# A change to a kernel

A Trainium2 kernel in Tile for eight cores. Each change is traced through the code before it is run; then its result is given, and at the end why.

## The inputs

From the reference program:

~~~python
kernel_name = 'mk_decoder_preln_d1_seqx_r4_4657a9'
~~~

The reference program's inputs, by name, type and shape, before any split over the cores:

~~~text
x: bfloat16 [8, 256, 512]
ctx_2048: bfloat16 [8, 256, 512]
L0_attn_in_proj_w: bfloat16 [10272, 512]
L0_attn_conv_w: bfloat16 [6144, 1, 4]
L0_attn_conv_b: bfloat16 [6144]
L0_attn_dt_bias: bfloat16 [32]
L0_attn_A_log: bfloat16 [32]
L0_attn_D: bfloat16 [32]
L0_attn_norm_w: bfloat16 [4096]
L0_attn_out_proj_w: bfloat16 [512, 4096]
L0_ffn_gate_up_proj: bfloat16 [4, 512, 1024]
L0_ffn_down_proj: bfloat16 [4, 512, 512]
~~~

## The kernel

This version passes the check below.

~~~python
import numpy as np
from contextlib import ExitStack
import concourse.bass as bass
import concourse.tile as tile
from concourse import mybir
ALL = ("core_a", "core_b", "hbm")
F32 = mybir.dt.float32
BF = mybir.dt.bfloat16
ACT = mybir.ActivationFunctionType
OP = mybir.AluOpType
AX = mybir.AxisListType
def input_shard_spec():
    return {"x": (ALL, None, None), "ctx_2048": (ALL, None, None)}
def _consts():
    ident = np.eye(128, dtype=np.float32)
    U = np.triu(np.ones((128, 128), np.float32))
    am = np.zeros((128, 128), np.float32)
    bm = np.zeros((128, 128), np.float32)
    for k in range(32):
        for i in range(4):
            am[96 + k, 4 * k + i] = 2.0 ** (30 * i)
            bm[96 + k, 4 * k + i] = -(2.0 ** (-14 - 30 * i))
        bm[96 + k, : 4 * k] = -(2.0**20)
    P = np.zeros((128, 128), np.float32)
    for tok in range(128):
        P[tok, (tok % 4) * 32 + tok // 4] = 1
    sel = np.zeros((128, 32), np.float32)
    for k in range(96):
        sel[k, k % 32] = 1
    bo = np.kron(np.eye(4), np.ones((32, 32))).astype(np.float32)
    mm = np.zeros((128, 4, 4), np.float32)
    for i in range(80):
        if i % 64 < 16:
            mm[i, (i % 64) // 4, i % 4] = 1
    return np.concatenate([ident, U, np.ones((128, 128), np.float32), bm, P, sel, bo, mm.reshape(128, 16), am], 1)
def kernel(tc, ins, outs):
    nc = tc.nc
    out = outs[0]
    x, ctx = ins["x"], ins["ctx_2048"]
    w_in, conv_w, conv_b = ins["L0_attn_in_proj_w"], ins["L0_attn_conv_w"], ins["L0_attn_conv_b"]
    w_out = ins["L0_attn_out_proj_w"]
    gup, dwn = ins["L0_ffn_gate_up_proj"], ins["L0_ffn_down_proj"]
    cnp = _consts()
    CW = cnp.shape[1]
    cd = nc.inline_tensor(cnp.astype(mybir.dt.np(BF)), name="kconst")
    V, S, G, T = nc.vector, nc.scalar, nc.gpsimd, nc.tensor
    with ExitStack() as st:
        cp = st.enter_context(tc.sbuf_pool(name="const", bufs=1))
        ps = st.enter_context(tc.psum_pool(name="ps", bufs=1))
        def bank(tag, bufs, shape, dt=F32, name=None):
            return ps.tile(shape, dt, name=name or tag, tag=tag, bufs=bufs)
        ET = mybir.EngineType
        st.enter_context(tc.manual_schedule(engines={ET.SP, ET.PE, ET.DVE, ET.Activation, ET.Pool}))
        def load_w(r0, R):
            w = wp.tile([128, 4, R], BF, name="w%d" % R, tag="w%d" % R, bufs=(1 if R == 32 else NW))
            nc.sync.dma_start_transpose(out=w[:], in_=w_in[r0 : r0 + R, :])
            return w
        NW = 8
        x_sb = cp.tile([128, 2, 512], BF, name="x_sb")
        S.dma_start(out=x_sb[:], in_=x[0].rearrange("(t p) e -> p t e", p=128))
        cst = cp.tile([128, CW], BF, name="cst")
        S.dma_start(out=cst[:], in_=cd[:, :])
        prm = cp.tile([48, 768], BF, name="prm")
        G.memset(prm[:, 640:768], 0.0)
        rows = cp.tile([128, 96], BF, name="rows")
        ctx_sb = cp.tile([128, 2, 512], BF, name="ctx_sb")
        wk = st.enter_context(tc.sbuf_pool(name="wk", bufs=1))
        wp = st.enter_context(tc.sbuf_pool(name="wst", bufs=1))
        wdt = load_w(10240, 32)
        nc.sync.dma_start(out=prm[:, 0:512], in_=conv_w.rearrange("(j p) o k -> j (p o k)", p=128))
        nc.sync.dma_start(out=prm[:, 512:640], in_=conv_b.rearrange("(j p) -> j p", p=128))
        nc.sync.dma_start(out=prm[0:32, 640:768], in_=ins["L0_attn_norm_w"].rearrange("(j p) -> j p", p=128))
        wbc = [load_w(8192, 512)]
        for i, n in enumerate(["L0_attn_dt_bias", "L0_attn_A_log", "L0_attn_D"]):
            nc.sync.dma_start(out=rows[:, 32 * i : 32 * i + 32], in_=ins[n][:].partition_broadcast(128))
        wbc += [load_w(8192 + 512 * i, 512) for i in range(1, 4)]
        wX, wZ, Wo = [], [], []
        for i in range(8):
            wX.append(load_w(4096 + 512 * i, 512))
            wZ.append(load_w(512 * i, 512))
            if i in (0, 2, 4, 7):
                j = min(i // 2, 3)
                wo = wp.tile([128, 8, 512], BF, name="wo", tag="wo", bufs=3)
                Wo.append(wo)
                nc.sync.dma_start_transpose(out=wo[:], in_=w_out[:, 1024 * j : 1024 * j + 1024])
            if i == 1:
                nc.sync.dma_start(out=ctx_sb[:], in_=ctx[0].rearrange("(t p) e -> p t e", p=128))
        gu, dn = [], []
        for hf in range(2):
            for e in range(4):
                w = wp.tile([128, 4, 512], BF, name="wgu", tag="w512", bufs=NW)
                nc.sync.dma_start(out=w[:], in_=gup[e].rearrange("(k p) f -> p k f", p=128)[:, :, 512 * hf : 512 * hf + 512])
                gu.append(w)
        for q in range(2):
            w = wp.tile([128, 8, 512], BF, name="wo", tag="wo", bufs=3)
            for e in range(2):
                nc.sync.dma_start(out=w[:, 4 * e : 4 * e + 4, :], in_=dwn[2 * q + e].rearrange("(k p) f -> p k f", p=128))
                dn.append(w[:, 4 * e : 4 * e + 4, :])
        ident = cst[:, 0:128]
        Ub = cst[:, 128:384]
        ones_bf = cst[:, 256:384]
        bmask = cst[:, 384:512]
        perm = cst[:, 512:640]
        sel = cst[:, 640:672]
        bones = cst[:, 672:800]
        mm = cst[:, 800:816].rearrange("p (j m) -> p j m", j=4)
        amask = cst[:, 816:944]
        S.preload_act_table_set("natural_log_exp_and_others")
        mhalf = cp.tile([128, 2], F32, name="mhalf")
        V.memset(mhalf[:], -0.5)
        xnT = cp.tile([128, 4, 256], BF, name="xnT")
        prT = cp.tile([128, 6, 48], F32, name="prT")
        ndt = cp.tile([128, 2, 32], F32, name="ndt")
        c96 = cp.tile([128, 384], BF, name="c96")
        selm = cp.tile([128, 32, 128], BF, name="selm")
        ctxT = cp.tile([128, 4, 8, 33], BF, name="ctxT")
        cA = [[cp.tile([128, 512], BF, name="cA%d%d" % (t, u)) for u in range(2)] for t in range(2)]
        qz = [cp.tile([128, 512], BF, name="qz%d" % hh) for hh in range(8)]
        mxr = cp.tile([128, 2, 128], BF, name="mxr")
        kmx = cp.tile([128, 2], F32, name="kmx")
        P = [cp.tile([128, 4, 512], BF, name="P%d" % i) for i in range(2)]
        rf = cp.tile([128, 96], F32, name="rf")
        x1 = [cp.tile([128, 512], F32, name="x1_%d" % t) for t in range(2)]
        x2 = [cp.tile([128, 512], F32, name="x2_%d" % t) for t in range(2)]
        qn = [cp.tile([128, 512], BF, name="qn%d" % t) for t in range(2)]
        flag = cp.tile([1, 2], mybir.dt.int32, name="flag")
        GE = (ET.PE, ET.DVE)
        SC = float(1.0 / np.sqrt(np.float32(32.0)))
        pa = st.enter_context(tc.sbuf_pool(name="pa", bufs=1))
        BC = pa.tile([128, 16, 256], BF, name="BC")
        CBm = pa.tile([128, 8, 384], BF, name="CBm")
        def stats(src, mv, sp):
            stt = sp.tile([128, 6], F32, name="lnst", tag="lnst", bufs=2)
            V.bn_stats(stt[:], src)
            V.bn_aggr(mv, stt[:])
        def rsq(var, n, mul, eps, sp):
            tmp = sp.tile([128, n], F32, name="rst%d" % n, tag="rst%d" % n, bufs=2)
            rs = sp.tile([128, n], F32, name="rsv%d" % n, tag="rsv%d" % n, bufs=2)
            V.tensor_scalar(tmp[:], var, mul, eps, OP.mult, OP.add)
            G.tensor_tensor(rs[:], tmp[:], mhalf[:, 0:n], OP.pow)
            return rs
        zps = []
        for i in range(4):
            zp = pa.tile([128, 2, 260], BF, name="zp%d" % i)
            G.memset(zp[:, :, 0:4], 0.0)
            zps.append(zp)
        xn = pa.tile([128, 2, 512], BF, name="xn")
        mv = pa.tile([128, 2, 2], F32, name="l1mv")
        for t in range(2):
            stats(x_sb[:, t, :], mv[:, t, :], pa)
        rs = rsq(mv[:, :, 1], 2, 1.0, 1e-5, pa)
        Uf = pa.tile([128, 256], F32, name="Uf")
        V.tensor_copy(Uf[:], Ub)
        for t in range(2):
            V.tensor_scalar(xn[:, t, :], x_sb[:, t, :], mv[:, t, 0:1], rs[:, t : t + 1], OP.subtract, OP.mult)
        tpp = bank("b", 3, [128, 6, 48], BF)
        for k in range(4):
            T.transpose(tpp[:, k, :], prm[:, 0:512].rearrange("j (p k) -> j p k", k=4)[:, :, k], ident[0:48, 0:48])
        T.transpose(tpp[:, 4, :], prm[:, 512:640], ident[0:48, 0:48])
        T.transpose(tpp[:, 5, :], prm[:, 640:768], ident[0:48, 0:48])
        for t in range(2):
            tp = bank("c", 2, [128, 4, 128], BF)
            for k in range(4):
                T.transpose(tp[:, k, :], xn[:, t, 128 * k : 128 * k + 128], ident)
            if t == 0:
                V.tensor_copy(xnT[:, :, 0:128], tp[:])
            else:
                V.tensor_copy(xnT[:, :, 128:256], tp[:])
        V.tensor_copy(prT[:], tpp[:])
        V.tensor_copy(rf[:], rows[:])
        f = lambda n, sh: pa.tile(sh, F32, name=n, bufs=1)
        eA = f("eA", [128, 32])
        S.activation(eA[:], rf[:, 32:64], ACT.Exp)
        def diag(blk, n):
            dg = pa.tile([128, n, 128], BF, name="dg", tag="dg%d" % n, bufs=4)
            G.affine_select(out=dg[:], in_=prT[:, 0:n, blk : blk + 1].to_broadcast([128, n, 128]),
                            compare_op=OP.is_equal, fill=0.0, base=0, pattern=[[0, n], [-1, 128]], channel_multiplier=1)
            return dg
        def mk_DI(g):
            d = pa.tile([128, 4, 128], BF, name="DIg", tag="DIg", bufs=L + 1)
            for i in range(4):
                h = 4 * g + i
                G.affine_select(out=d[:, i, :], in_=rf[:, 64 + h : 65 + h].to_broadcast([128, 128]),
                                compare_op=OP.is_equal, fill=0.0, base=0, pattern=[[-1, 128]], channel_multiplier=1)
            return d
        def mk_sel(q):
            G.tensor_copy(selm[0:96, 8 * q : 8 * q + 8], sel[0:96, 8 * q : 8 * q + 8, None].to_broadcast([96, 8, 128]))
            G.tensor_copy(selm[96:128, 8 * q : 8 * q + 8], amask[96:128, None, :].to_broadcast([32, 8, 128]))
        dps = bank("c", 2, [128, 2, 32])
        for t in range(2):
            for k in range(4):
                T.matmul(dps[:, t, :], xnT[:, k, 128 * t : 128 * t + 128], wdt[:, k, :], start=(k == 0), stop=(k == 3))
        v = f("v", [128, 2, 32])
        V.tensor_tensor(v[:], dps[:], rf[:, None, 0:32].to_broadcast([128, 2, 32]), OP.add)
        av_ = f("av", [128, 2, 32])
        V.scalar_tensor_tensor(av_[:], v[:], -1.0, v[:], OP.mult, OP.max)
        ev = f("ev", [128, 2, 32])
        S.activation(ev[:], av_[:], ACT.Exp, scale=-1.0)
        lg = f("lg1", [128, 2, 32])
        S.activation(lg[:], ev[:], ACT.Ln, bias=1.0)
        dt_f = f("dtf", [128, 2, 32])
        V.scalar_tensor_tensor(dt_f[:], v[:], 0.0, lg[:], OP.max, OP.add)
        dcl = f("dcl", [128, 2, 32])
        V.tensor_scalar(dcl[:], dt_f[:], 1e-37, None, OP.max)
        ldt = f("ldt", [128, 2, 32])
        S.activation(ldt[:], dcl[:], ACT.Ln)
        a3 = f("a3", [128, 2, 3, 32])
        for t in range(2):
            V.scalar_tensor_tensor(a3[:, t], dt_f[:, t : t + 1, :].to_broadcast([128, 3, 32]), -1.0,
                                   eA[:, None, :].to_broadcast([128, 3, 32]), OP.mult, OP.mult)
        def cums():
            cc = bank("c", 2, [128, 2, 32])
            T.matmul(cc[:, 0, :], Uf[:, 0:128], a3[:, 0, 0, :], start=True, stop=True)
            T.matmul(cc[:, 1, :], Uf[:, 0:128], a3[:, 1, 0, :], start=True, stop=False)
            T.matmul(cc[:, 1, :], Uf[:, 128:256], a3[:, 0, 0, :], start=False, stop=True)
            cr = bank("c", 2, [96, 256])
            a3m = a3[:].rearrange("p t r h -> p t (r h)")
            T.matmul(cr[:], a3m[:, 0, :], Uf[:], start=True, stop=False)
            T.matmul(cr[:, 128:256], a3m[:, 1, :], Uf[:, 0:128], start=False, stop=True)
            V.tensor_tensor(ndt[:], ldt[:], cc[:], OP.subtract)
            H = pa.tile([96, 256], BF, name="cH", bufs=1)
            V.tensor_copy(H[:], cr[:])
            R1 = pa.tile([96, 256], F32, name="cR1", bufs=1)
            V.tensor_tensor(R1[:], cr[:], H[:], OP.subtract)
            V.tensor_copy(c96[0:32, 0:256], H[0:32, :])
            M1 = pa.tile([96, 256], BF, name="cM1", bufs=1)
            V.tensor_copy(M1[:], R1[:])
            V.tensor_tensor(R1[:], R1[:], M1[:], OP.subtract)
            V.tensor_copy(c96[32:64, 0:256], M1[32:64, :])
            V.tensor_copy(c96[64:96, 0:256], R1[64:96, :])
            V.tensor_copy(c96[0:96, 256:384], c96[0:96, 128:256])
        L = 4
        zi = [0]
        def proj(w, pr):
            p = bank("a", 3, [128, 2, 256])
            for b in range(2):
                c0 = (2 * pr + b) * 128
                for k in range(4):
                    T.matmul(p[:, b, :], w[:, k, c0 : c0 + 128], xnT[:, k, :], start=(k == 0), stop=(k == 3))
            return p
        def zpad(p):
            zp = zps[zi[0] % 4]
            zi[0] += 1
            S.copy(zp[:, :, 4:260], p[:])
            return zp
        def dconv(zp, blk0):
            acc = pa.tile([128, 2, 256], BF, name="cacc", tag="cacc", bufs=2)
            for b in range(2):
                blk = blk0 + b
                V.tensor_scalar(acc[:, b, :], zp[:, b, 4:260], prT[:, 3, blk : blk + 1], prT[:, 4, blk : blk + 1], OP.mult, OP.add)
            for k in (2, 1, 0):
                for b in range(2):
                    blk = blk0 + b
                    V.scalar_tensor_tensor(acc[:, b, :], zp[:, b, k + 1 : k + 257], prT[:, k, blk : blk + 1], acc[:, b, :], OP.mult, OP.add)
            return acc
        def bc_pe(i, zp, dgs):
            cv = bank("b", 3, [128, 2, 256])
            for b in range(2):
                for k in range(4):
                    T.matmul(cv[:, b, :], dgs[b][:, k, :], zp[:, b, k + 1 : k + 257], start=(k == 0), stop=(k == 3))
            return cv
        def bc_pe_silu(i, cv):
            for b in range(2):
                blk = 2 * i + b
                S.activation(BC[:, blk, :], cv[:, b, :], ACT.Silu, bias=prT[:, 4, 32 + blk : 33 + blk])
        def x_pe(zp, dgs):
            cv = bank("b", 3, [128, 2, 2, 128], name="xcv")
            for b in range(2):
                for t in range(2):
                    for k in range(4):
                        T.matmul(cv[:, t, b, :], zp[:, b, 128 * t + k + 1 : 128 * t + k + 129], dgs[b][:, k, :], start=(k == 0), stop=False)
                    T.matmul(cv[:, t, b, :], ones_bf, dgs[b][:, 4, :], start=False, stop=True)
            return cv
        def x_tr(acc):
            cv = bank("b", 3, [128, 2, 2, 128], BF, name="xtr")
            for b in range(2):
                for t in range(2):
                    T.transpose(cv[:, t, b, :], acc[:, b, 128 * t : 128 * t + 128], ident)
            return cv
        Xs, zs, Ds, Es, ys, hs = {}, {}, {}, {}, {}, {}
        def bc_exp(g, t):
            h0 = 4 * g
            E = Es[g, t] = pa.tile([128, 4, 128 + 128 * t], BF, name="E%d" % t, tag="E%d" % t, bufs=2)
            if t == 0:
                bc = bank("a", 3, [128, 4, 128])
                for i in range(4):
                    T.matmul(bc[:, i, :], selm[:, h0 + i, :], c96[:, 0:128], start=True, stop=True)
                for i in range(4):
                    S.activation(E[:, i, :], bc[:, i, :], ACT.Exp, bias=ndt[:, 0, h0 + i : h0 + i + 1])
                return
            for j in range(2):
                bc = bank("a", 3, [128, 2, 256])
                for i in range(2):
                    T.matmul(bc[:, i, :], selm[:, h0 + 2 * j + i, :], c96[:, 128:384], start=True, stop=True)
                for i in range(2):
                    h = h0 + 2 * j + i
                    for s in range(2):
                        S.activation(E[:, 2 * j + i, 128 * s : 128 * s + 128], bc[:, i, 128 * s : 128 * s + 128], ACT.Exp, bias=ndt[:, s, h : h + 1])
        def emul(g, t):
            E, g0 = Es[g, t], 4 * (g % 2)
            if t == 0:
                V.tensor_tensor(E[:], E[:], CBm[:, g0 : g0 + 4, 0:128], OP.mult)
                V.tensor_tensor(E[:], E[:], Ds[g][:], OP.add)
                return
            for j in range(2):
                V.tensor_tensor(E[:, 2 * j : 2 * j + 2, :], E[:, 2 * j : 2 * j + 2, :], CBm[:, g0 + 2 * j : g0 + 2 * j + 2, 128:384], OP.mult)
            V.tensor_tensor(E[:, :, 128:256], E[:, :, 128:256], Ds[g][:], OP.add)
        def y_mm(g, t):
            E = Es.pop((g, t))
            y = ys[g, t] = bank("b", 3, [128, 4, 128], name="y")
            for i in range(4):
                for s in range(t + 1):
                    T.matmul(y[:, i, :], Xs[g][:, s, i, :], E[:, i, 128 * s : 128 * s + 128], start=(s == 0), stop=(s == t))
        def gate(g, t, eng=None):
            hT = pa.tile([128, 4, 128], BF, name="hT", tag="hT", bufs=4)
            V.tensor_tensor(hT[:], ys.pop((g, t))[:], zs[g][:, :, 128 * t : 128 * t + 128], OP.mult)
            h2 = pa.tile([128, 4, 128], BF, name="h2", tag="h2", bufs=2)
            (eng or G).tensor_tensor(h2[:], hT[:], hT[:], OP.mult)
            hs[g, t] = (hT, h2)
        def outp(g, t):
            op = bank("c", 2, [128, 512], name="op")
            for i in range(4):
                T.matmul(op[:], hs[g, t][0][:, i, :], Wo[g // 2][:, (4 * g + i) % 8, :], start=(i == 0), stop=(i == 3))
            return op
        def sumsq(l):
            ss = bank("b", 3, [128, len(l)], name="ss")
            for n, (g, t) in enumerate(l):
                h2 = hs.pop((g, t))[1]
                for i in range(4):
                    T.matmul(ss[:, n : n + 1], h2[:, i, :], ones_bf[:, 0:1], start=(i == 0), stop=(i == 3))
            return rsq(ss[:], len(l), 1.0 / 512, 1e-6, pa)
        def acc_x1(g, t, op, rs):
            V.scalar_tensor_tensor(x1[t][:], op[:], rs, x_sb[:, t, :] if g == 0 else x1[t][:], OP.mult, OP.add)
        def cb_mm(g):
            cb = bank("c", 2, [128, 384], name="cb")
            T.matmul(cb[:, 0:256], BC[:, g, 0:128], BC[:, 8 + g, :], start=True, stop=True)
            T.matmul(cb[:, 256:384], BC[:, g, 128:256], BC[:, 8 + g, 128:256], start=True, stop=True)
            V.tensor_copy(CBm[:, g, :], cb[:])
        def mk_dgs(i):
            dgs[i] = [diag(32 + 2 * i, 4), diag(33 + 2 * i, 4)]
        DV = (1, 3)
        dgs, zp, cv = {}, {}, {}
        mk_dgs(0)
        mk_dgs(2)
        zp[0] = zpad(proj(wbc[0], 0))
        zp[1] = zpad(proj(wbc[0], 1))
        a1 = dconv(zp[1], 34)
        cums()
        zp[2] = zpad(proj(wbc[1], 0))
        cv[0] = bc_pe(0, zp[0], dgs[0])
        bc_pe_silu(0, cv[0])
        mk_dgs(4)
        zp[3] = zpad(proj(wbc[1], 1))
        S.activation(BC[:, 2:4, :], a1[:], ACT.Silu)
        cv[2] = bc_pe(2, zp[2], dgs[2])
        bc_pe_silu(2, cv[2])
        mk_dgs(5)
        a3_ = dconv(zp[3], 38)
        zp[4] = zpad(proj(wbc[2], 0))
        zp[5] = zpad(proj(wbc[2], 1))
        mk_dgs(6)
        cv[4] = bc_pe(4, zp[4], dgs[4])
        bc_pe_silu(4, cv[4])
        zp[6] = zpad(proj(wbc[3], 0))
        S.activation(BC[:, 6:8, :], a3_[:], ACT.Silu)
        cv[5] = bc_pe(5, zp[5], dgs[5])
        bc_pe_silu(5, cv[5])
        mk_dgs(7)
        zp[7] = zpad(proj(wbc[3], 1))
        cb_mm(0)
        cb_mm(1)
        cv[6] = bc_pe(6, zp[6], dgs[6])
        bc_pe_silu(6, cv[6])
        xd = {0: [diag(0, 5), diag(1, 5)]}
        G.memset(c96[96:128, 128:256], 0.0)
        G.tensor_copy(c96[96:128, 0:128], bmask[96:128, :])
        G.tensor_copy(c96[96:128, 256:384], bmask[96:128, :])
        mk_sel(0)
        z0 = zpad(proj(wX[0], 0))
        cb_mm(2)
        cb_mm(3)
        cv[7] = bc_pe(7, zp[7], dgs[7])
        bc_pe_silu(7, cv[7])
        def attn_consts(t):
            G.tensor_copy(cA[t][0][0:64, :], ctx_sb[0:64, t, :])
            G.memset(cA[t][0][64:128, :], -1.0)
            G.tensor_copy(cA[t][1][64:128, :], ctx_sb[64:128, t, :])
            G.memset(cA[t][1][0:64, :], -1.0)
        k2s = {}
        def attn_ctx(t):
            tp = bank("c", 2, [128, 4, 128], BF)
            for k in range(4):
                T.transpose(tp[:, k, :], ctx_sb[:, t, 128 * k : 128 * k + 128], ident)
            V.tensor_copy(ctxT[:, :, 4 * t : 4 * t + 4, 0:32], tp[:].rearrange("p k (h c) -> p k h c", h=4))
            k2s[t] = pa.tile([128, 512], BF, name="k2", tag="k2", bufs=1)
            V.tensor_tensor(k2s[t][:], ctx_sb[:, t, :], ctx_sb[:, t, :], OP.mult)
        def attn_kb(t):
            kb = bank("c", 2, [128, 512], name="kb")
            T.matmul(kb[:], bones, k2s[t][:], start=True, stop=True)
            V.tensor_reduce(kmx[:, t : t + 1], kb[:], AX.X, OP.max)
        Ds[0] = mk_DI(0)
        for g in range(8):
            todo = [(g - lag, t) for t, lag in ((0, 1), (1, L)) if g - lag >= 0]
            Xs[g] = pa.tile([128, 2, 4, 128], BF, name="Xg", tag="Xg", bufs=L + 1)
            zs[g] = pa.tile([128, 4, 256], BF, name="zg", tag="zg", bufs=L + 1)
            if g > 0:
                z0 = zpad(proj(wX[g], 0))
            z1 = zpad(proj(wX[g], 1))
            acc = dconv(z1, 4 * g + 2)
            bc_exp(g, 0)
            if g + 1 - L >= 0:
                bc_exp(g + 1 - L, 1)
            if g == 0:
                cb_mm(4)
                cb_mm(5)
            for w in todo:
                y_mm(*w)
            cv0 = x_pe(z0, xd.pop(g))
            for w in todo:
                gate(*w)
            pz0 = proj(wZ[g], 0)
            S.activation(Xs[g][:, :, 0:2, :], cv0[:], ACT.Silu)
            S.activation(zs[g][:, 0:2, :], pz0[:], ACT.Silu)
            if g == 0:
                cb_mm(6)
                cb_mm(7)
            pz1 = proj(wZ[g], 1)
            S.activation(zs[g][:, 2:4, :], pz1[:], ACT.Silu)
            ops = []
            if todo:
                ops.append(outp(*todo[0]))
            cv1 = x_tr(acc)
            S.activation(Xs[g][:, :, 2:4, :], cv1[:], ACT.Silu)
            if len(todo) > 1:
                ops.append(outp(*todo[1]))
            emul(g, 0)
            if g + 1 - L >= 0:
                emul(g + 1 - L, 1)
            for j in range(4 * g, 4 * g + 4):
                V.tensor_scalar(Wo[j // 8][:, j % 8, :], Wo[j // 8][:, j % 8, :], prT[:, 5, j : j + 1], None, OP.mult)
            if todo:
                rs = sumsq(todo)
                for n, (gg, t) in enumerate(todo):
                    acc_x1(gg, t, ops[n], rs[:, n : n + 1])
            if g < 7:
                xd[g + 1] = [diag(4 * g + 4, 5), diag(4 * g + 5, 5)]
                Ds[g + 1] = mk_DI(g + 1)
            if g in (0, 2, 4):
                mk_sel(g // 2 + 1)
            if g == 1:
                G.memset(mxr[:], 0.0)
                V.memset(ctxT[:, :, :, 32:33], 1.0)
                for hh in range(8):
                    V.memset(qz[hh][:], 0.0)
            if g in (3, 5):
                attn_consts((g - 3) // 2)
                attn_ctx((g - 3) // 2)
            if g in (4, 6):
                attn_kb((g - 4) // 2)
        TMAX = float(32.0 * 75.0 * 75.0)
        oks, ons, fst = {}, {}, {}
        def ln_a(src, key):
            m = wk.tile([128, 2], F32, name="lnmv", tag="lnmv", bufs=2)
            stats(src, m[:], wk)
            fst[key] = (m, rsq(m[:, 1:2], 1, 1.0, 1e-5, wk))
        def ln_b(src, dst, key):
            m, r = fst.pop(key)
            V.tensor_scalar(dst, src, m[:, 0:1], r[:], OP.subtract, OP.mult)
        def q_apply(t):
            ln_b(x1[t][:], qn[t][:], ("q", t))
            q2 = wk.tile([128, 512], BF, name="q2", tag="q2", bufs=1)
            V.tensor_tensor(q2[:], qn[t][:], qn[t][:], OP.mult)
            for j in range(4):
                V.tensor_copy(qz[4 * t + j][32 * j : 32 * j + 32, :], qn[t][32 * j : 32 * j + 32, :])
            return q2
        def q_bound(t, q2):
            qb = bank("c", 2, [128, 512], name="qb")
            T.matmul(qb[:], bones, q2[:], start=True, stop=True)
            qmx = wk.tile([128, 1], F32, name="qmx", tag="qmx", bufs=2)
            V.tensor_reduce(qmx[:], qb[:], AX.X, OP.max)
            oks[t] = wk.tile([128, 1], BF, name="ok", tag="ok", bufs=2)
            V.tensor_scalar(oks[t][:], qmx[:], kmx[:, t : t + 1], TMAX, OP.mult, OP.is_le)
        def q_flag(t):
            fl = bank("c", 2, [1, 1], name="fl")
            T.matmul(fl[:], oks[t][:], ones_bf[:, 0:1], start=True, stop=True)
            V.tensor_copy(flag[:, t : t + 1], fl[:])
        def guard(t):
            v = nc.values_load(flag[0:1, t : t + 1], engines=GE, min_val=0, max_val=128)
            with tc.If(v < 128, preferred_fallthrough_block=False):
                row_max(t)
        def logits(t, j):
            Pj = P[j % 2]
            for n in range(4):
                lt = bank("a", 3, [128, 512], name="lt")
                T.matmul(lt[:], cA[t][j // 2][:, 128 * n : 128 * n + 128], qz[4 * t + j][:], start=True, stop=True)
                S.activation(Pj[:, n, :], lt[:], ACT.Exp, scale=SC)
        def av(t, j):
            hh, Pj = 4 * t + j, P[j % 2]
            if j == 0:
                ons[t] = wk.tile([128, 4, 4, 32], BF, name="on", tag="on", bufs=2)
            ov = bank("b", 3, [128, 4, 33], name="ov")
            for m in range(4):
                for n in range(4):
                    T.matmul(ov[:, m, :], Pj[:, n, 128 * m : 128 * m + 128], ctxT[:, n, hh, :], start=(n == 0), stop=(n == 3))
            rd = wk.tile([128, 4], F32, name="rd", tag="rd", bufs=2)
            V.reciprocal(rd[:], ov[:, :, 32])
            V.tensor_tensor(ons[t][:, :, j, :], ov[:, :, 0:32], rd[:, :, None].to_broadcast([128, 4, 32]), OP.mult)
        def fin(t):
            at = bank("b", 3, [128, 4, 128], name="at")
            for m in range(4):
                T.matmul(at[:, m, :], ons[t][:, m].rearrange("p j c -> p (j c)"), ident, start=True, stop=True)
            V.tensor_tensor(x2[t][:], at[:].rearrange("p a b -> p (a b)"), x1[t][:], OP.add)
        def row_max(t):
            for j in range(4):
                for m in range(4):
                    lg = bank("a", 3, [128, 512], name="lgf")
                    T.matmul(lg[:], qz[4 * t + j][:, 128 * m : 128 * m + 128], cA[t][j // 2][:], start=True, stop=True)
                    c = 4 * j + m
                    V.tensor_reduce(mxr[:, t, c : c + 1], lg[:], AX.X, OP.max)
            V.tensor_copy(mxr[:, t, 64:80], mxr[:, t, 0:16])
            mT = bank("b", 3, [80, 128], BF, name="mT")
            T.transpose(mT[:], mxr[:, t, 0:80], ident)
            for j in range(4):
                r0 = 64 if j // 2 == 0 else 0
                V.tensor_tensor(qz[4 * t + j][r0 : r0 + 16, :].rearrange("p (a b) -> p a b", a=4),
                                mT[r0 : r0 + 16, None, :].to_broadcast([16, 4, 128]),
                                mm[r0 : r0 + 16, j, :, None].to_broadcast([16, 4, 128]), OP.mult)
        F = {}
        def f_x2b(t):
            F["x2b", t] = wk.tile([128, 512], BF, name="x2b", tag="x2b", bufs=2)
            G.tensor_copy(F["x2b", t][:], x2[t][:])
        def f_tr(t):
            tp = bank("b", 3, [128, 4, 128], BF, name="tpx")
            for k in range(4):
                T.transpose(tp[:, k, :], F["xf", t][:, 128 * k : 128 * k + 128], perm)
            F["xfT", t] = wk.tile([128, 4, 128], BF, name="xfT", tag="xfT", bufs=2)
            V.tensor_copy(F["xfT", t][:], tp[:])
        def f_xf(t):
            F["xf", t] = wk.tile([128, 512], BF, name="xf", tag="xf", bufs=2)
            ln_b(x2[t][:], F["xf", t][:], ("f", t))
        def f_gu(t, hf):
            pg = F["pg", t, hf] = bank("c", 2, [128, 512], name="pg")
            for k in range(4):
                for e in range(4):
                    T.matmul(pg[32 * e : 32 * e + 32, :], F["xfT", t][:, k, 32 * e : 32 * e + 32],
                             gu[4 * hf + e][:, k, :], start=(k == 0), stop=(k == 3), tile_position=(0, 32 * e))
            if hf == 0:
                F["th", t] = wk.tile([128, 512], F32, name="th", tag="th", bufs=1)
                S.activation(F["th", t][:], pg[:], ACT.Tanh, scale=0.5)
        def f_act1(t):
            th = F["th", t]
            V.scalar_tensor_tensor(th[:], th[:], 1.0, F["pg", t, 0][:], OP.add, OP.mult)
        def f_act2(t):
            F["it", t] = wk.tile([128, 512], BF, name="it", tag="it", bufs=1)
            V.scalar_tensor_tensor(F["it", t][:], F["th", t][:], 0.5, F["pg", t, 1][:], OP.mult, OP.mult)
        def f_tr2(t):
            tp = bank("b", 3, [128, 4, 128], BF, name="tpi")
            for k in range(4):
                T.transpose(tp[:, k, :], F["it", t][:, 128 * k : 128 * k + 128], ident)
            F["iT", t] = wk.tile([128, 4, 128], BF, name="iT", tag="iT", bufs=1)
            V.tensor_copy(F["iT", t][:], tp[:])
        def f_dn(t):
            o = bank("b", 3, [128, 512], name="o")
            T.matmul(o[:], perm, F["x2b", t][:], start=True, stop=False, skip_group_check=True)
            for k in range(4):
                for e in range(4):
                    T.matmul(o[32 * e : 32 * e + 32, :], F["iT", t][:, k, 32 * e : 32 * e + 32], dn[e][:, k, :],
                             start=False, stop=(k == 3), skip_group_check=True, tile_position=(0, 32 * e))
            V.tensor_copy(mine[t][:], o[:])
        mine = [wk.tile([128, 512], BF, name="mine%d" % t) for t in range(2)]
        eb = {}
        eb1 = wk.tile([128, 8, 512], BF, name="eb1")
        def gather(t):
            eb[t] = wp.tile([128, 8, 512], BF, name="wo", tag="wo", bufs=3) if t == 0 else eb1
            with tc.collective(replica_groups=[list(range(8))], shared_outs=[eb[t][:]], sems=1) as c:
                (recv,) = c.sems
                c.remote_dma_broadcast_einops(eb[t][:], mine[t][:], remote_sem=recv, repeat="R p f -> S p R f")
                c.wait_inc(recv, 16, acquire=[eb[t][:]])
            for e in range(4):
                eng = nc.sync if e % 2 == 0 else nc.scalar
                eng.dma_start(out=out.rearrange("r (t g e) h -> t e g r h", t=2, e=4)[t, e],
                              in_=eb[t][32 * e : 32 * e + 32, :, :])
        def op1(g, t):
            op = outp(g, t)
            rs = sumsq([(g, t)])
            acc_x1(g, t, op, rs[:])
        y_mm(7, 0)
        y_mm(4, 1)
        gate(7, 0)
        bc_exp(5, 1)
        gate(4, 1)
        op1(7, 0)
        ln_a(x1[0][:], ("q", 0))
        emul(5, 1)
        op1(4, 1)
        bc_exp(6, 1)
        y_mm(5, 1)
        gate(5, 1)
        q2 = q_apply(0)
        emul(6, 1)
        op1(5, 1)
        q_bound(0, q2)
        bc_exp(7, 1)
        y_mm(6, 1)
        gate(6, 1)
        q_flag(0)
        emul(7, 1)
        op1(6, 1)
        guard(0)
        logits(0, 0)
        y_mm(7, 1)
        gate(7, 1)
        logits(0, 1)
        op1(7, 1)
        ln_a(x1[1][:], ("q", 1))
        av(0, 0)
        logits(0, 2)
        q2 = q_apply(1)
        av(0, 1)
        q_bound(1, q2)
        logits(0, 3)
        q_flag(1)
        av(0, 2)
        guard(1)
        logits(1, 0)
        av(0, 3)
        fin(0)
        ln_a(x2[0][:], ("f", 0))
        f_x2b(0)
        logits(1, 1)
        av(1, 0)
        f_xf(0)
        logits(1, 2)
        f_tr(0)
        av(1, 1)
        logits(1, 3)
        f_gu(0, 0)
        av(1, 2)
        f_gu(0, 1)
        av(1, 3)
        fin(1)
        ln_a(x2[1][:], ("f", 1))
        f_act1(0)
        f_x2b(1)
        f_xf(1)
        f_act2(0)
        f_tr(1)
        f_tr2(0)
        f_gu(1, 0)
        f_dn(0)
        f_gu(1, 1)
        f_act1(1)
        gather(0)
        f_act2(1)
        f_tr2(1)
        f_dn(1)
        gather(1)
~~~

## The check

Each version is built for the chip and then run in the instruction-level simulator with its race detector on. The run must end, and the outputs must be finite and agree with the reference within bounds. A version can fail by a data race, a semaphore race, a deadlock, NaN or inf, wrong values, a read of memory that it has not written, or a refusal by the build. The simulator fills memory that was never written with NaN and refuses most reads of bytes that still belong to an earlier tile. Tile gives a tile its slot at its first write; tiles of one tag take their slots in the order in which the code first writes them, while other ready work may be reordered; a deadlock over slots is found when the kernel is built.

## Change 1, to the kernel above

~~~diff
--- before.py
+++ after.py
@@ -108,6 +108,8 @@
         S.preload_act_table_set("natural_log_exp_and_others")
         mhalf = cp.tile([128, 2], F32, name="mhalf")
         V.memset(mhalf[:], -0.5)
+        wmt = cp.tile([128, 512], BF, name="wmt")
+        V.memset(wmt[:], 0.001)
         xnT = cp.tile([128, 4, 256], BF, name="xnT")
         prT = cp.tile([128, 6, 48], F32, name="prT")
         ndt = cp.tile([128, 2, 32], F32, name="ndt")
@@ -124,7 +126,7 @@
         x2 = [cp.tile([128, 512], F32, name="x2_%d" % t) for t in range(2)]
         qn = [cp.tile([128, 512], BF, name="qn%d" % t) for t in range(2)]
         flag = cp.tile([1, 2], mybir.dt.int32, name="flag")
-        GE = (ET.PE, ET.DVE)
+        GE = (ET.PE, ET.DVE, ET.Activation)
         SC = float(1.0 / np.sqrt(np.float32(32.0)))
         pa = st.enter_context(tc.sbuf_pool(name="pa", bufs=1))
         BC = pa.tile([128, 16, 256], BF, name="BC")
@@ -139,6 +141,10 @@
             V.tensor_scalar(tmp[:], var, mul, eps, OP.mult, OP.add)
             G.tensor_tensor(rs[:], tmp[:], mhalf[:, 0:n], OP.pow)
             return rs
+        def warm(n):
+            d = bank("a", 3, [128, 512], name="warm")
+            for _ in range(n):
+                T.matmul(d[:], wmt[:, 0:128], wmt[:], start=True, stop=True)
         zps = []
         for i in range(4):
             zp = pa.tile([128, 2, 260], BF, name="zp%d" % i)
@@ -149,6 +155,7 @@
         for t in range(2):
             stats(x_sb[:, t, :], mv[:, t, :], pa)
         rs = rsq(mv[:, :, 1], 2, 1.0, 1e-5, pa)
+        warm(6)
         Uf = pa.tile([128, 256], F32, name="Uf")
         V.tensor_copy(Uf[:], Ub)
         for t in range(2):
@@ -158,6 +165,7 @@
             T.transpose(tpp[:, k, :], prm[:, 0:512].rearrange("j (p k) -> j p k", k=4)[:, :, k], ident[0:48, 0:48])
         T.transpose(tpp[:, 4, :], prm[:, 512:640], ident[0:48, 0:48])
         T.transpose(tpp[:, 5, :], prm[:, 640:768], ident[0:48, 0:48])
+        warm(5)
         for t in range(2):
             tp = bank("c", 2, [128, 4, 128], BF)
             for k in range(4):
@@ -229,7 +237,7 @@
             V.tensor_copy(c96[32:64, 0:256], M1[32:64, :])
             V.tensor_copy(c96[64:96, 0:256], R1[64:96, :])
             V.tensor_copy(c96[0:96, 256:384], c96[0:96, 128:256])
-        L = 4
+        L = 3
         zi = [0]
         def proj(w, pr):
             p = bank("a", 3, [128, 2, 256])
@@ -280,7 +288,7 @@
         Xs, zs, Ds, Es, ys, hs = {}, {}, {}, {}, {}, {}
         def bc_exp(g, t):
             h0 = 4 * g
-            E = Es[g, t] = pa.tile([128, 4, 128 + 128 * t], BF, name="E%d" % t, tag="E%d" % t, bufs=2)
+            E = Es[g, t] = pa.tile([128, 4, 128 + 128 * t], BF, name="E%d" % t, tag="E%d" % t, bufs=2 + t)
             if t == 0:
                 bc = bank("a", 3, [128, 4, 128])
                 for i in range(4):
@@ -388,14 +396,14 @@
             G.memset(cA[t][1][0:64, :], -1.0)
         k2s = {}
         def attn_ctx(t):
-            tp = bank("c", 2, [128, 4, 128], BF)
+            tp = bank("b", 3, [128, 4, 128], BF)
             for k in range(4):
                 T.transpose(tp[:, k, :], ctx_sb[:, t, 128 * k : 128 * k + 128], ident)
             V.tensor_copy(ctxT[:, :, 4 * t : 4 * t + 4, 0:32], tp[:].rearrange("p k (h c) -> p k h c", h=4))
             k2s[t] = pa.tile([128, 512], BF, name="k2", tag="k2", bufs=1)
             V.tensor_tensor(k2s[t][:], ctx_sb[:, t, :], ctx_sb[:, t, :], OP.mult)
         def attn_kb(t):
-            kb = bank("c", 2, [128, 512], name="kb")
+            kb = bank("b", 3, [128, 512], name="kb")
             T.matmul(kb[:], bones, k2s[t][:], start=True, stop=True)
             V.tensor_reduce(kmx[:, t : t + 1], kb[:], AX.X, OP.max)
         Ds[0] = mk_DI(0)
@@ -406,13 +414,13 @@
             if g > 0:
                 z0 = zpad(proj(wX[g], 0))
             z1 = zpad(proj(wX[g], 1))
+            if g == 0:
+                cb_mm(4)
+                cb_mm(5)
             acc = dconv(z1, 4 * g + 2)
             bc_exp(g, 0)
             if g + 1 - L >= 0:
                 bc_exp(g + 1 - L, 1)
-            if g == 0:
-                cb_mm(4)
-                cb_mm(5)
             for w in todo:
                 y_mm(*w)
             cv0 = x_pe(z0, xd.pop(g))
@@ -421,9 +429,6 @@
             pz0 = proj(wZ[g], 0)
             S.activation(Xs[g][:, :, 0:2, :], cv0[:], ACT.Silu)
             S.activation(zs[g][:, 0:2, :], pz0[:], ACT.Silu)
-            if g == 0:
-                cb_mm(6)
-                cb_mm(7)
             pz1 = proj(wZ[g], 1)
             S.activation(zs[g][:, 2:4, :], pz1[:], ACT.Silu)
             ops = []
@@ -434,6 +439,9 @@
             if len(todo) > 1:
                 ops.append(outp(*todo[1]))
             emul(g, 0)
+            if g == 0:
+                cb_mm(6)
+                cb_mm(7)
             if g + 1 - L >= 0:
                 emul(g + 1 - L, 1)
             for j in range(4 * g, 4 * g + 4):
@@ -468,10 +476,10 @@
             V.tensor_scalar(dst, src, m[:, 0:1], r[:], OP.subtract, OP.mult)
         def q_apply(t):
             ln_b(x1[t][:], qn[t][:], ("q", t))
+            for j in range(4):
+                V.tensor_copy(qz[4 * t + j][32 * j : 32 * j + 32, :], qn[t][32 * j : 32 * j + 32, :])
             q2 = wk.tile([128, 512], BF, name="q2", tag="q2", bufs=1)
             V.tensor_tensor(q2[:], qn[t][:], qn[t][:], OP.mult)
-            for j in range(4):
-                V.tensor_copy(qz[4 * t + j][32 * j : 32 * j + 32, :], qn[t][32 * j : 32 * j + 32, :])
             return q2
         def q_bound(t, q2):
             qb = bank("c", 2, [128, 512], name="qb")
@@ -488,6 +496,10 @@
             v = nc.values_load(flag[0:1, t : t + 1], engines=GE, min_val=0, max_val=128)
             with tc.If(v < 128, preferred_fallthrough_block=False):
                 row_max(t)
+                for j in range(4):
+                    logits(t, j)
+                    if j < 3:
+                        av(t, j)
         def logits(t, j):
             Pj = P[j % 2]
             for n in range(4):
@@ -585,44 +597,46 @@
             rs = sumsq([(g, t)])
             acc_x1(g, t, op, rs[:])
         y_mm(7, 0)
-        y_mm(4, 1)
-        gate(7, 0)
-        bc_exp(5, 1)
-        gate(4, 1)
-        op1(7, 0)
+        bc_exp(6, 1)
+        gate(7, 0, V)
+        y_mm(5, 1)
+        op70 = outp(7, 0)
+        rs70 = sumsq([(7, 0)])
+        emul(6, 1)
+        acc_x1(7, 0, op70, rs70[:])
         ln_a(x1[0][:], ("q", 0))
-        emul(5, 1)
-        op1(4, 1)
-        bc_exp(6, 1)
-        y_mm(5, 1)
-        gate(5, 1)
+        gate(5, 1, V)
+        bc_exp(7, 1)
+        op51 = outp(5, 1)
+        rs51 = sumsq([(5, 1)])
+        y_mm(6, 1)
         q2 = q_apply(0)
-        emul(6, 1)
-        op1(5, 1)
+        acc_x1(5, 1, op51, rs51[:])
+        logits(0, 0)
+        gate(6, 1, V)
+        emul(7, 1)
+        logits(0, 1)
+        op61 = outp(6, 1)
+        rs61 = sumsq([(6, 1)])
+        y_mm(7, 1)
         q_bound(0, q2)
-        bc_exp(7, 1)
-        y_mm(6, 1)
-        gate(6, 1)
+        acc_x1(6, 1, op61, rs61[:])
+        gate(7, 1, V)
         q_flag(0)
-        emul(7, 1)
-        op1(6, 1)
+        av(0, 0)
+        op71 = outp(7, 1)
+        rs71 = sumsq([(7, 1)])
+        logits(0, 2)
+        acc_x1(7, 1, op71, rs71[:])
+        ln_a(x1[1][:], ("q", 1))
+        av(0, 1)
+        q2 = q_apply(1)
+        logits(0, 3)
+        av(0, 2)
         guard(0)
-        logits(0, 0)
-        y_mm(7, 1)
-        gate(7, 1)
-        logits(0, 1)
-        op1(7, 1)
-        ln_a(x1[1][:], ("q", 1))
-        av(0, 0)
-        logits(0, 2)
-        q2 = q_apply(1)
-        av(0, 1)
         q_bound(1, q2)
-        logits(0, 3)
+        logits(1, 0)
         q_flag(1)
-        av(0, 2)
-        guard(1)
-        logits(1, 0)
         av(0, 3)
         fin(0)
         ln_a(x2[0][:], ("f", 0))
@@ -633,24 +647,25 @@
         logits(1, 2)
         f_tr(0)
         av(1, 1)
+        f_gu(0, 0)
+        f_gu(0, 1)
         logits(1, 3)
-        f_gu(0, 0)
+        f_act1(0)
+        f_act2(0)
         av(1, 2)
-        f_gu(0, 1)
+        guard(1)
+        f_tr2(0)
         av(1, 3)
         fin(1)
         ln_a(x2[1][:], ("f", 1))
-        f_act1(0)
+        f_dn(0)
         f_x2b(1)
         f_xf(1)
-        f_act2(0)
         f_tr(1)
-        f_tr2(0)
+        gather(0)
         f_gu(1, 0)
-        f_dn(0)
         f_gu(1, 1)
         f_act1(1)
-        gather(0)
         f_act2(1)
         f_tr2(1)
         f_dn(1)
~~~

### Trace

1. Hunks in order.
- `wmt` [128,512] BF, memset to 0.001 on Vector.
- `GE` gains Activation.
- `warm(n)`: tag "a" bank, n matmuls, no reader; called with 6 and 5.
- `L = 3`: Xg, zg and DIg go from 5 to 4 slots, and the t=1 lag shrinks.
- E tag: E0 has 2 slots, E1 has 3.
- `attn_ctx` and `attn_kb` banks move from "c" to "b".
- `cb_mm(4..7)` move inside trip g=0.
- `q_apply`: the qz copies go before q2.
- `guard`: after `row_max(t)` the If body runs `logits(t, j)` for j=0..3 and `av(t, j)` for j=0..2.
- The tail is reordered, gates go to Vector, and both guards move later.

2. warm. `V.memset(wmt[:], 0.001)` precedes both calls and covers all columns read. Both operands are bf16 in SBUF, and the output is 512 fp32, exactly one bank. Each matmul has start=True, so nothing accumulates from stale bits. A "warm" tile is released after its last matmul, so later "a" tiles wait only on earlier work. Closed.

3. SBUF size. Per partition, Xg drops 2048 B, zg 2048 B and DIg 1024 B; E1 grows 2048 B and wmt 1024 B. The sum falls by 2048 B.

4. L=3, coverage. Trip g handles (g-1,0) and (g-3,1), and makes E for (g-2,1). At g=2: `bc_exp(0,1)`, `emul(0,1)`. At g=3: `bc_exp(1,1)`, then `y_mm(0,1)` on an E already multiplied. At g=7: `bc_exp(5,1)`, `y_mm(4,1)`, `emul(5,1)`. The tail does y for 7,0 / 5,1 / 6,1 / 7,1 and emul for 6,1 / 7,1. No group is missed or repeated.

5. L=3, slots. At trip g, Xs[g] is first written while Xs[g-3] is still needed: the live set is g-3..g, four tiles in four slots. zs is the same. Xs[g] is written after `y_mm(g-3,1)` anyway. Ds[g+1] is made after `emul(g-2,1)`, with g-1, g and g+1 live. E1 has at most two live plus one being released, inside 3. E0 has g and g-1 live, exactly 2.

6. cb_mm order. `emul(0,0)` reads CBm 0..3, written before the loop. CBm 4..7 are first read by `emul(1,0)`, after `cb_mm(6)` and `cb_mm(7)`. BC blocks 12..15 are written before the loop. Each "c" tile is drained by its own `tensor_copy`.

7. Tag "b". In a trip two y tiles plus cv0 fill three slots; `gate` reads the ys before cv1 needs one. `sumsq` follows, and `rsq` drains it. `attn_ctx` and `attn_kb` come after that and drain at once. k2 has one slot: the kb read at g=4 precedes the new write at g=5. No cycle.

8. Tail, tag "c" (2 slots). op61 is live across `q_bound(0, q2)`: op61 and qb make two. `q_flag(0)` comes after `acc_x1(6,1,...)`. pg(0,0) and pg(0,1) are both live until `f_act2(0)`, and no other "c" tile is opened between. `f_gu(1,0)` comes later. Tag "a" tiles drain immediately.

9. x1 and P. x1[0] gets (7,0) before `ln_a`. x1[1] gets 5, 6, 7 and then `ln_a`. P[0]: `logits(0,0)`, `av(0,0)`, `logits(0,2)`, `av(0,2)`. P[1]: `logits(0,1)`, `av(0,1)`, `logits(0,3)`. The If ends with logits(0,3) in P[1], which the later `av(0,3)` reads on either path. Vector gates use only Vector-legal operands: one PSUM input y, an SBUF z, and SBUF h2.

10. The guard body. Is anything created inside the If and read outside it? `av` contains `if j == 0: ons[t] = wk.tile([128, 4, 4, 32], BF, name="on", tag="on", bufs=2)`. The Python body of the `tc.If` is traced always, whatever v is at run time. Trace for t=0:
- `av(0, 0)` outside: ons[0] = tile A, column j=0 written.
- `av(0, 1)` and `av(0, 2)` write A columns 1 and 2.
- `guard(0)`: the traced `av(0,0)` sets ons[0] = tile B, and columns 0, 1, 2 of B are written only by instructions under the If.
- `av(0, 3)` outside writes column 3 of B.
- `fin(0)` reads `ons[t][:, m].rearrange("p j c -> p (j c)")`: all four columns of B.
A is never read.

11. Is the If taken? The flag sums 128 entries of `qmx * kmx <= TMAX`, and TMAX = 180000. The q bound is at most 512 after a layer norm. For ordinary unit-scale ctx a head's 32 squares sum to tens, so the product is thousands. The flag is then 128, `v < 128` is false, and the body is skipped. The input scale is not printed, but the guard is built as a rare path.

12. With the body skipped, columns 0..2 of B have no writer at run time. Could B share A's slot and so hold the right numbers? "on" has 2 slots, and at B's first write A has used one. If B takes the unused slot, its bytes were never written and hold NaN. If it takes A's slot, the bytes belong to the earlier tile A and the read is refused. Which slot is chosen is not printed; both end in an illegal read at the first matmul of `fin(0)`.

13. Same for t=1: `guard(1)` sits after `av(1, 2)`, so ons[1] is replaced and only j=3 is filled outside. `fin(1)` repeats the fault, later. The other tiles made in the body (lt, ov, rd, lgf, mT) are dead at its end, and P is fixed storage.

14. Remaining places. Adding Activation to GE gives that engine the value it needs to branch, since the body now has `S.activation`. q_apply's swap has no dependence between its halves. `gather(0)` takes a "wo" slot freed by Wo[3], last read by `outp(7,1)`, earlier. th, it and iT with one slot each: the t=0 readers precede the t=1 writes.

15. Weighing. Loop lag, slots, banks and space hold. The one fault is certain whenever the guard is not taken: `fin(0)` reads three quarters of a tile whose only writers sit in the skipped branch. The forecast is a read of never-written or still-foreign bytes; NaN in the output is the same fault seen later. A pass would need the branch taken or A's slot reused with no refusal.

Verdict before the run: it reads memory that it has not written, or goes out of bounds (chance of passing: 9 in 100).

### Result

The version read memory that it had not written, or went out of bounds.

~~~text
concourse.bass_interp.WorkerFailure: Worker process crashed during simulation: 1 (exit code 1), 2 (exit code 1), 3 (exit code 1), 4 (exit code 1), 5 (exit code 1), 6 (exit code 1), 7 (exit code 1), 8 (exit code 1)
Worker 1 raised RuntimeError: Attempt to read data for sbuf tensor on_2211 (id: 256) accessed memory that's partially uninitialized
(The other workers' errors are in this exception's `raised`, and on stderr.)
~~~

## Trying a fix

Step 10 names it: `on_2211` matches the replacement "on" tile, likely that of `guard(0)`, partly uninitialized because only column 3 has a writer outside the skipped body. `ons[t]` must be created once per t, so that the guarded `av` rewrites it; this also mends `guard(1)`.

~~~diff
--- before.py
+++ after.py
@@ -509,5 +509,5 @@
         def av(t, j):
             hh, Pj = 4 * t + j, P[j % 2]
-            if j == 0:
+            if t not in ons:
                 ons[t] = wk.tile([128, 4, 4, 32], BF, name="on", tag="on", bufs=2)
             ov = bank("b", 3, [128, 4, 33], name="ov")
~~~

`av(t, 0)` outside the branch creates the tile; the guarded calls overwrite columns 0 to 2 of it, and `av(t, 3)` fills column 3 on either path, so `fin(t)` reads a complete tile. Tag "on" now needs two tiles for its two slots, and no space is added. The risk left is a fault in the reordered tail, such as the earlier `gather(0)`, hidden by the early stop; traced by hand, none shows. Chance of passing: 83 in 100.

The patched version passed the check.

The run confirms that one tile per `t` is complete on the path the run took; it shows nothing of the other arm, and the patched version was not run on a chip. The patch cures the fault, adds no ordering that the shared tile does not need, and gives up nothing of the change. The one edit serves both `guard(0)` and `guard(1)`; no other place needs mending.

## Why change 1 failed

The rule comes from the code: Python traces the `tc.If` body whatever `v` is, so a dictionary entry rebound in it stays rebound when the arm is skipped at run time. In the first kernel `av(t, 0)` was called once per `t`, and the body held only `row_max(t)`, which protected the line.

A chip would be harmed (not run): with tile B in the unused slot, `fin` would use leftover bytes for three quarters of the attention result.

The trace in hindsight. Step 10 decided it, by following `ons[t]` through the traced arm and then through the skipped one.

Step 11 is false at "The q bound is at most 512". `bones` sums 32 rows per column, and each row's 512 squares sum to about 512, so the cap is about 32 × 512 = 16384. The skipped arm did not follow from that bound and rested on a guess about the input scale; the result settles it.

Step 8 is false at "are both live until `f_act2(0)`": the first, pg(0,0), is last read in `f_act1(0)`. The "c" count still holds.

Step 5 is false at "Xs[g] is first written while Xs[g-3] is still needed", as its own later sentence shows: the last read of Xs[g-3] is `y_mm(g-3,1)`, which the trip issues before `S.activation(Xs[g][:, :, 0:2, :], cv0[:], ACT.Silu)`. In program order `gate(g-3,1)`, which reads zs[g-3], likewise stands before the first write of zs[g]. Three groups are live at that write, so four slots are enough and the conclusion stands.

Step 12 left the slot open; the message says uninitialized, which fits the unused slot, but it does not name the slot.

To carry over. When a helper that makes a tile and binds it to a Python name or dictionary entry is newly called inside a `tc.If` body, check which tile that name or entry holds after the body, and who writes each part that is read later when the body is skipped.
